# Rescheduling of the context copy, the block's last score half and the per-block finish in a hand-synchronised masked-attention kernel

A Trainium2 kernel in raw Bass, reviewed for correctness before it was run.

## The reference

~~~python
import numpy as np
import jax
import jax.numpy as jnp
def _softmax(x, axis=-1):
    return jax.nn.softmax(x, axis=axis)
def _gelu(x):
    return jax.nn.gelu(x, approximate=True)
def _silu(x):
    return jax.nn.silu(x)
def _sigmoid(x):
    return jax.nn.sigmoid(x)
def _layernorm(x, axis=-1, eps=1e-05):
    m = jnp.mean(x, axis=axis, keepdims=True)
    v = jnp.var(x, axis=axis, keepdims=True)
    return (x - m) / jnp.sqrt(v + eps)
def _scatter_add(tgt, idx, src, axis=0):
    return tgt.at[idx].add(src)
def _segment_sum(src, seg, n):
    return jax.ops.segment_sum(src, seg, n)
kernel_name = 'mk_rec_standalone_d1_rec_r8_fbc810'
def setup_inputs(seed: int=0):
    np.random.seed(seed)
    _w = jnp.asarray
    def _rec_inputs():
        import jax
        import jax.numpy as jnp
        _rk = jax.random.key(seed)
        r_target_key = -0.00154741 + 1.00114 * jax.random.normal(jax.random.fold_in(_rk, 1), (512, 64), jnp.float32)
        r_item_keys = -0.00010897 + 0.999902 * jax.random.normal(jax.random.fold_in(_rk, 2), (512, 200, 64), jnp.float32)
        r_item_values = 0.000157846 + 1.00013 * jax.random.normal(jax.random.fold_in(_rk, 3), (512, 200, 64), jnp.float32)
        r_mask = jax.random.randint(jax.random.fold_in(_rk, 4), (512, 200), 0, 2, jnp.int32)
        return (r_target_key, r_item_keys, r_item_values, r_mask)
    r_target_key, r_item_keys, r_item_values, r_mask = _rec_inputs()
    def _L0_rec_setup():
        import jax, jax.numpy as jnp
        import numpy as np
        B, L, D = (512, 200, 64)
        key = jax.random.key(seed)
        ks = jax.random.split(key, 7)
        target_key = jax.random.normal(ks[0], (B, D), dtype=jnp.float32)
        item_keys = jax.random.normal(ks[1], (B, L, D), dtype=jnp.float32)
        item_values = jax.random.normal(ks[2], (B, L, D), dtype=jnp.float32)
        mask = jax.random.randint(ks[3], (B, L), 0, 2, dtype=jnp.int32)
        scale = 1.0 / np.sqrt(D)
        W_target = jax.random.uniform(ks[4], (D, D), jnp.float32, -scale, scale)
        W_item = jax.random.uniform(ks[5], (D, D), jnp.float32, -scale, scale)
        W_value = jax.random.uniform(ks[6], (D, D), jnp.float32, -scale, scale)
        return {'target_key': target_key, 'item_keys': item_keys, 'item_values': item_values, 'mask': mask, 'W_target': W_target, 'W_item': W_item, 'W_value': W_value}
    _L0_rec_all = _L0_rec_setup()
    _L0_rec_in = {k: v for k, v in _L0_rec_all.items() if k in ('W_target', 'W_item', 'W_value')}
    del _L0_rec_all
    return {'r_target_key': r_target_key, 'r_item_keys': r_item_keys, 'r_item_values': r_item_values, 'r_mask': r_mask, 'L0_rec_W_target': _L0_rec_in['W_target'], 'L0_rec_W_item': _L0_rec_in['W_item'], 'L0_rec_W_value': _L0_rec_in['W_value']}
def reference(r_target_key, r_item_keys, r_item_values, r_mask, L0_rec_W_target, L0_rec_W_item, L0_rec_W_value):
    import jax
    import jax.numpy as jnp
    def _L0_rec_ref(target_key, item_keys, item_values, mask, W_target, W_item, W_value):
        import jax, jax.numpy as jnp
        import numpy as np
        B, L, D = (512, 200, 64)
        scaler = jnp.float32(D) ** 0.5
        q = target_key @ W_target.T
        k = jnp.einsum('bld,ed->ble', item_keys, W_item)
        v = jnp.einsum('bld,ed->ble', item_values, W_value)
        scores = jnp.einsum('bd,bld->bl', q, k) / scaler
        scores = scores + -100000000.0 * (1.0 - mask.astype(scores.dtype))
        w = jax.nn.softmax(scores, axis=1)
        return jnp.einsum('bl,bld->bd', w, v)
    y = _L0_rec_ref(r_target_key, r_item_keys, r_item_values, r_mask, L0_rec_W_target, L0_rec_W_item, L0_rec_W_value)
    return y
_drawn_inputs = setup_inputs
def setup_inputs(seed=0):
    import zlib
    import numpy as np
    out = dict(_drawn_inputs(seed))
    spreads = {}
    factors = {}
    for name, (base, spread) in spreads.items():
        noise = np.random.default_rng([zlib.crc32(name.encode()), seed]).standard_normal(out[name].shape)
        drawn = base * np.exp(spread * noise) if base else spread * noise
        out[name] = jnp.asarray(drawn.astype(out[name].dtype))
    for name, factor in factors.items():
        out[name] = (out[name] * factor).astype(out[name].dtype)
    return out
~~~

## The kernel before

This version deadlocked:

~~~text
DeadlockException: Deadlock detected!
simulate(): machine quiescent with 9 timeline(s) still parked — deadlock:
  core 0 I-1441: parked on DeviceAcquire { device: Engine { engine: PE, component: WAIT_STAGE }, role: OTHER, parts: DeviceParts { mask: 65535, mode: 0 } }
  core 0 I-1441: parked on SemWait { wait: SyncWait { sync_type: semaphore, id: 152, ant_name: Some("s_context"), wait_mode: sem_ge_imm, wait_value: Some(2), wait_reg: None }, receive_overhead_ns: 29 }
  core 0 I-1443: parked on DeviceAcquire { device: Engine { engine: PE, component: WAIT_STAGE }, role: OTHER, parts: DeviceParts { mask: 65535, mode: 0 } }
  core 0 I-2097: parked on SemWait { wait: SyncWait { sync_type: semaphore, id: 131, ant_name: Some("s_keys_b"), wait_mode: sem_ge_reg, wait_value: None, wait_reg: Some("SP_tmp_93") }, receive_overhead_ns: 0 }
  core 0 I-2117: parked on SemWait { wait: SyncWait { sync_type: semaphore, id: 154, ant_name: Some("s_result"), wait_mode: sem_ge_reg, wait_value: None, wait_reg: Some("Activation_Activation___fori_394_i_snap_397") }, receive_overhead_ns: 4 }
  core 0 I-316: parked on SemWait { wait: SyncWait { sync_type: semaphore, id: 145, ant_name: Some("s_exp"), wait_mode: sem_ge_reg, wait_value: None, wait_reg: Some("Pool_tmp_312") }, receive_overhead_ns: 8 }
  core 0 I-618: parked on SemWait { wait: SyncWait { sync_type: semaphore, id: 135, ant_name: Some("s_scored_b"), wait_mode: sem_ge_imm, wait_value: Some(16), wait_reg: None }, receive_overhead_ns: 11 }
[cut]
~~~

~~~python
from contextlib import ExitStack
import concourse.bass as bass
from concourse import mybir
ALU = mybir.AluOpType
ACT = mybir.ActivationFunctionType
F32 = mybir.dt.float32
AX_X = mybir.AxisListType.X
P = 128
CH = 8
TB = P // CH
BT = 8
GT = 4
GB = BT // GT
KILL = -1.0e38
MASKED = 1.0e8
def masked_attention_kernel(nc, target, keys, values, mask, w_target, w_item, w_value, out):
    B, L, D = keys.shape
    JL = L // CH
    NP = (JL + 1) // 2
    NS = 2 * NP
    NT = B // TB
    NBLK = NT // BT
    NPA = (NP + 1) // 2
    NPB = NP - NPA
    UB = BT * TB
    assert 2 * D == P and JL * CH == L and JL % 2 == 1 and NT % BT == 0 and UB == P and B <= 512
    pair_item = [min(2 * k, JL - 2) for k in range(NP)]
    keys_tiled = keys.rearrange("(t b) (c j) d -> t (b c) (j d)", b=TB, c=CH)
    values_tiled = values.rearrange("(t b) (c j) d -> t (b c) (j d)", b=TB, c=CH)
    mask_tiled = mask.rearrange("(t b) (c j) -> (b c) t j", b=TB, c=CH)
    out_blocks = out.rearrange("(n u) d -> n u d", u=UB)
    with ExitStack() as ctx:
        def sb(name, shape, dt=F32):
            return ctx.enter_context(nc.sbuf_tensor(name, shape, dt))
        def psum(name, shape):
            return ctx.enter_context(nc.psum_tensor(name, shape, F32))
        def sem(name):
            return ctx.enter_context(nc.semaphore(name))
        key_ring = sb("key_ring", [P, BT, JL * D])
        value_ring = sb("value_ring", [P, BT, JL * D])
        ident = sb("ident", [P, P])
        own_user = sb("own_user", [P, TB])
        ones = sb("ones", [P, 1])
        target_sb = sb("target_sb", [P, B // P, D])
        w_target_sb = sb("w_target_sb", [D, D])
        w_item_twice = sb("w_item_twice", [D, 2, D])
        w_value_twice = sb("w_value_twice", [D, 2, D])
        target_t = sb("target_t", [D, B])
        w_target_t = sb("w_target_t", [D, D])
        w_value_t = sb("w_value_t", [P, D])
        query_t = sb("query_t", [D, B])
        query_diag = sb("query_diag", [P, NT, 2, TB])
        mask_sb = sb("mask_sb", [P, NT, JL], mask.dtype)
        mask_bias = sb("mask_bias", [P, NT, NS])
        keys_t_a = sb("keys_t_a", [P, NPA * P])
        keys_t_b = sb("keys_t_b", [P, NPB * P])
        picked = sb("picked", [P, NS, TB])
        scores = sb("scores", [P, BT, NS])
        chunk_max = sb("chunk_max", [P, BT])
        user_max = sb("user_max", [GT, TB])
        user_max_rep = sb("user_max_rep", [GT, TB, CH])
        expd = sb("expd", [P, BT, NS])
        exp_sum = sb("exp_sum", [P, BT])
        weights_diag = sb("weights_diag", [P, BT, NS, TB])
        exp_sum_diag = sb("exp_sum_diag", [P, BT, TB])
        context_t = sb("context_t", [P, BT, TB])
        inv_sum = sb("inv_sum", [P, 1])
        result = sb("result", [P, D])
        ps_keys_a = psum("ps_keys_a", [P, 1024])
        ps_keys_b = psum("ps_keys_b", [P, 1024])
        ps_scores = psum("ps_scores", [P, 2, 512])
        ps_context = psum("ps_context", [P, 512])
        ps_misc = psum("ps_misc", [P, 512])
        ps_max_t = ps_misc[0:GT, 0:P]
        ps_max_back = ps_misc[:, P:P + GT]
        ps_sum = ps_misc[:, P + GT:P + GT + 1]
        ps_project = ps_misc[:, 192:192 + D]
        ps_w_target_t = ps_misc[0:D, 256:256 + D]
        ps_w_value_t = ps_misc[:, 320:320 + D]
        ps_target_t = ps_scores[0:D, 0, 0:B]
        ps_query_t = ps_scores[0:D, 1, 0:B]
        ps_query2 = ps_context[:, 0:B]
        context_cols = ps_context[:, 0:BT * 2 * TB].rearrange("p (s j b) -> p s j b", s=BT, j=2)
        s_targets = sem("s_targets")
        s_weights = sem("s_weights")
        s_mask = sem("s_mask")
        s_key = [sem(f"s_key{s}") for s in range(BT)]
        s_value = [sem(f"s_value{s}") for s in range(BT)]
        s_fill = sem("s_fill")
        s_ident = sem("s_ident")
        s_own = sem("s_own")
        s_zeroed = sem("s_zeroed")
        s_small_t = sem("s_small_t")
        s_small_t_copied = sem("s_small_t_copied")
        s_query = sem("s_query")
        s_query_copied = sem("s_query_copied")
        s_query2 = sem("s_query2")
        s_query_diag = sem("s_query_diag")
        s_mask_bias = sem("s_mask_bias")
        s_keys_a = sem("s_keys_a")
        s_keys_b = sem("s_keys_b")
        s_copied_a = sem("s_copied_a")
        s_copied_b = sem("s_copied_b")
        s_scored_a = sem("s_scored_a")
        s_scored_b = sem("s_scored_b")
        s_picked = sem("s_picked")
        s_scores = sem("s_scores")
        s_biased = sem("s_biased")
        s_chunk_max = sem("s_chunk_max")
        s_max_t = sem("s_max_t")
        s_user_max = sem("s_user_max")
        s_user_max_rep = sem("s_user_max_rep")
        s_max_back = sem("s_max_back")
        s_shifted = sem("s_shifted")
        s_exp = sem("s_exp")
        s_exp_sum = sem("s_exp_sum")
        s_spread = sem("s_spread")
        s_weighted = sem("s_weighted")
        s_sum_diag = sem("s_sum_diag")
        s_sum = sem("s_sum")
        s_inv_sum = sem("s_inv_sum")
        s_context = sem("s_context")
        s_project = sem("s_project")
        s_result = sem("s_result")
        s_stored = sem("s_stored")
        block = ctx.enter_context(nc.Block())
        @block.sync
        def _(sp):
            def load_key(i, s, first):
                if not first:
                    sp.wait_ge(s_keys_b, BT * (i - 1) + s + 1)
                sp.dma_start(key_ring[:, s, :], keys_tiled[i * BT + s]).then_inc(s_key[s], 16)
            def load_value(i, s, first):
                if not first:
                    sp.wait_ge(s_weighted, BT * (i - 1) + s + 1)
                sp.dma_start(value_ring[:, s, :], values_tiled[i * BT + s]).then_inc(s_value[s], 16)
            for s in range(BT):
                load_key(0, s, True)
            for s in range(BT):
                load_key(1, s, False)
                load_value(0, s, True)
            with sp.Fori(2, NBLK) as i:
                for s in range(BT):
                    load_key(i, s, False)
                    load_value(i - 1, s, False)
            for s in range(BT):
                load_value(NBLK - 1, s, False)
        @block.gpsimd
        def _(pool):
            nc.gpsimd.memset(ident[:], 0.0).then_inc(s_fill, 1)
            pool.wait_ge(s_fill, 1)
            nc.gpsimd.affine_select(out=ident[:], in_=ident[:], compare_op=ALU.not_equal, fill=1.0, base=0,
                                    pattern=[[-1, P]], channel_multiplier=1).then_inc(s_ident, 1)
            nc.gpsimd.memset(own_user[:], 1.0).then_inc(s_fill, 1)
            pool.wait_ge(s_fill, 2)
            nc.gpsimd.affine_select(out=own_user[:], in_=own_user[:], compare_op=ALU.is_ge, fill=0.0, base=0,
                                    pattern=[[-CH, TB]], channel_multiplier=1).then_inc(s_fill, 1)
            pool.wait_ge(s_fill, 3)
            nc.gpsimd.affine_select(out=own_user[:], in_=own_user[:], compare_op=ALU.is_ge, fill=0.0, base=CH - 1,
                                    pattern=[[CH, TB]], channel_multiplier=-1).then_inc(s_own, 1)
            pool.wait_ge(s_own, 1)
            def spread(i, s, first):
                if s % GT == 0:
                    pool.wait_ge(s_exp, GB * i + s // GT + 1)
                if not first:
                    pool.wait_ge(s_weighted, BT * (i - 1) + s + 1)
                nc.gpsimd.tensor_tensor(
                    weights_diag[:, s], expd[:, s, :].unsqueeze(2).to_broadcast([P, NS, TB]),
                    own_user[:].unsqueeze(1).to_broadcast([P, NS, TB]), ALU.mult).then_inc(s_spread, 1)
            for s in range(BT):
                spread(0, s, True)
            with pool.Fori(1, NBLK) as i:
                for s in range(BT):
                    spread(i, s, False)
        @block.scalar
        def _(act):
            act.dma_start(target_sb[:], target.rearrange("(n p) d -> p n d", p=P)).then_inc(s_targets, 16)
            act.dma_start(w_target_sb[:], w_target).then_inc(s_weights, 16)
            for j in range(2):
                act.dma_start(w_item_twice[:, j], w_item).then_inc(s_weights, 16)
                act.dma_start(w_value_twice[:, j], w_value).then_inc(s_weights, 16)
            act.dma_start(mask_sb[:], mask_tiled).then_inc(s_mask, 16)
            act.wait_ge(s_small_t, 1)
            nc.scalar.copy(target_t[:], ps_target_t).then_inc(s_small_t_copied, 1)
            act.wait_ge(s_query, 1)
            nc.scalar.mul(query_t[:], ps_query_t, float(D) ** -0.5).then_inc(s_query_copied, 1)
            def exponentials(g):
                act.wait_ge(s_shifted, g + 1)
            def step(i, s, first):
                t = BT * i + s
                act.wait_ge(s_keys_a, t + 1)
                if not (first and s == 0):
                    act.wait_ge(s_scored_a, t)
                nc.scalar.copy(keys_t_a[:], ps_keys_a[:, 0:NPA * P]).then_inc(s_copied_a, 1)
                if s == 2 and not first:
                    exp_group(GB * i - 1, GB - 1)
                if s == 2 + GT:
                    exp_group(GB * i, 0)
                act.wait_ge(s_keys_b, t + 1)
                if not (first and s == 0):
                    act.wait_ge(s_scored_b, t)
                nc.scalar.copy(keys_t_b[:], ps_keys_b[:, 0:NPB * P]).then_inc(s_copied_b, 1)
            def exp_group(g, half):
                act.wait_ge(s_shifted, g + 1)
                if half is not None:
                    pass
                rows = slice(half * GT, half * GT + GT)
                nc.scalar.activation(expd[:, rows, :], scores[:, rows, :], ACT.Exp).then_inc(s_exp, 1)
            def store(i):
                act.wait_ge(s_result, i + 1)
                act.dma_start(out_blocks[i], result[:]).then_inc(s_stored, 16)
            for s in range(BT):
                step(0, s, True)
            with act.Fori(1, NBLK) as i:
                for s in range(BT):
                    step(i, s, False)
                store(i - 1)
            exp_group(GB * NBLK - 1, GB - 1)
            store(NBLK - 1)
            act.wait_ge(s_stored, 16 * NBLK)
        @block.vector
        def _(dve):
            nc.vector.memset(ones[:], 1.0).then_inc(s_zeroed, 1)
            nc.vector.memset(query_diag[:], 0.0).then_inc(s_zeroed, 1)
            nc.vector.memset(mask_bias[:], KILL).then_inc(s_zeroed, 1)
            dve.wait_ge(s_small_t, 2)
            nc.vector.tensor_copy(w_target_t[:], ps_w_target_t).then_inc(s_small_t_copied, 1)
            nc.vector.tensor_copy(w_value_t[:], ps_w_value_t).then_inc(s_small_t_copied, 1)
            dve.wait_ge(s_query2, 1)
            dve.wait_ge(s_zeroed, 3)
            for j in range(2):
                half = slice(j * D, j * D + D)
                nc.vector.tensor_copy(query_diag[half, :, j, :],
                                      ps_query2[half, :].rearrange("p (t b) -> p t b", b=TB)).then_inc(s_query_diag, 1)
            dve.wait_ge(s_mask, 16)
            nc.vector.tensor_scalar(mask_bias[:, :, 0:JL - 1], mask_sb[:, :, 0:JL - 1], -1.0, MASKED,
                                    ALU.add, ALU.mult).then_inc(s_mask_bias, 1)
            nc.vector.tensor_scalar(mask_bias[:, :, NS - 1:NS], mask_sb[:, :, JL - 1:JL], -1.0, MASKED,
                                    ALU.add, ALU.mult).then_inc(s_mask_bias, 1)
            dve.wait_ge(s_own, 1)
            dve.wait_ge(s_mask_bias, 2)
            def pick_scores(i, s, first):
                t = BT * i + s
                dve.wait_ge(s_scored_b, t + 1)
                if not (first and s == 0):
                    dve.wait_ge(s_scores, t)
                products = ps_scores[:, s % 2, 0:NS * TB].rearrange("p (n b) -> p n b", b=TB)
                nc.vector.tensor_tensor(picked[:], products, own_user[:].unsqueeze(1).to_broadcast([P, NS, TB]),
                                        ALU.mult).then_inc(s_picked, 1)
                dve.wait_ge(s_picked, t + 1)
                nc.vector.tensor_reduce(scores[:, s, :], picked[:], AX_X, ALU.add).then_inc(s_scores, 1)
            def bias_and_chunk_max(i, h):
                g = GB * i + h
                rows = slice(h * GT, h * GT + GT)
                dve.wait_ge(s_scores, GT * (g + 1))
                nc.vector.tensor_tensor(scores[:, rows, :], scores[:, rows, :],
                                        mask_bias[:, bass.ds(g * GT, GT), :], ALU.add).then_inc(s_biased, 1)
                dve.wait_ge(s_biased, g + 1)
                nc.vector.tensor_reduce(chunk_max[:, rows], scores[:, rows, :], AX_X, ALU.max).then_inc(s_chunk_max, 1)
            def user_maxima(g):
                dve.wait_ge(s_max_t, g + 1)
                nc.vector.tensor_reduce(user_max[:], ps_max_t.rearrange("t (b c) -> t b c", c=CH), AX_X,
                                        ALU.max).then_inc(s_user_max, 1)
                dve.wait_ge(s_user_max, g + 1)
                nc.vector.tensor_copy(user_max_rep[:], user_max[:].unsqueeze(2).to_broadcast([GT, TB, CH])) \
                    .then_inc(s_user_max_rep, 1)
            def shift(g, h):
                rows = slice(h * GT, h * GT + GT)
                dve.wait_ge(s_max_back, g + 1)
                nc.vector.tensor_tensor(scores[:, rows, :], scores[:, rows, :],
                                        ps_max_back.unsqueeze(2).to_broadcast([P, GT, NS]),
                                        ALU.subtract).then_inc(s_shifted, 1)
            def sum_exponentials(g, h):
                rows = slice(h * GT, h * GT + GT)
                dve.wait_ge(s_exp, g + 1)
                nc.vector.tensor_reduce(exp_sum[:, rows], expd[:, rows, :], AX_X, ALU.add).then_inc(s_exp_sum, 1)
                dve.wait_ge(s_exp_sum, g + 1)
                nc.vector.tensor_tensor(exp_sum_diag[:, rows, :], exp_sum[:, rows].unsqueeze(2).to_broadcast([P, GT, TB]),
                                        own_user[:].unsqueeze(1).to_broadcast([P, GT, TB]),
                                        ALU.mult).then_inc(s_sum_diag, 1)
            def finish(i, first):
                dve.wait_ge(s_sum, i + 1)
                if not first:
                    dve.wait_ge(s_result, i)
                nc.vector.reciprocal(inv_sum[:], ps_sum).then_inc(s_inv_sum, 1)
                dve.wait_ge(s_weighted, BT * (i + 1))
                for j in range(2):
                    half = slice(j * D, j * D + D)
                    nc.vector.tensor_copy(context_t[half, :, :], context_cols[half, :, j, :]).then_inc(s_context, 1)
                dve.wait_ge(s_inv_sum, i + 1)
                dve.wait_ge(s_project, i + 1)
                if not first:
                    dve.wait_ge(s_stored, 16 * i)
                nc.vector.tensor_scalar(result[:], ps_project, inv_sum[:, 0:1], None, ALU.mult).then_inc(s_result, 1)
            def step(i, s, first):
                if s == 0 and not first:
                    user_maxima(GB * i - 1)
                if s == GT:
                    user_maxima(GB * i)
                pick_scores(i, s, first)
                if s == 1 and not first:
                    shift(GB * i - 1, GB - 1)
                if s == 1 + GT:
                    shift(GB * i, 0)
                if s == 3 and not first:
                    sum_exponentials(GB * i - 1, GB - 1)
                if s == 3 + GT:
                    sum_exponentials(GB * i, 0)
                if s % GT == GT - 1:
                    bias_and_chunk_max(i, s // GT)
            for s in range(BT):
                step(0, s, True)
            for s in range(BT):
                step(1, s, False)
            finish(0, True)
            with dve.Fori(2, NBLK) as i:
                for s in range(BT):
                    step(i, s, False)
                finish(i - 1, False)
            user_maxima(GB * NBLK - 1)
            shift(GB * NBLK - 1, GB - 1)
            sum_exponentials(GB * NBLK - 1, GB - 1)
            finish(NBLK - 1, False)
        @block.tensor
        def _(pe):
            pe.wait_ge(s_ident, 1)
            pe.wait_ge(s_targets, 16)
            for n in range(B // P):
                last = nc.tensor.transpose(ps_target_t[:, n * P:(n + 1) * P], target_sb[:, n, :], ident[:])
            last.then_inc(s_small_t, 1)
            pe.wait_ge(s_weights, 16 * 5)
            nc.tensor.transpose(ps_w_target_t, w_target_sb[:], ident[0:D, 0:D])
            nc.tensor.transpose(ps_w_value_t, w_value_twice[:].rearrange("e j d -> e (j d)"),
                                ident[0:D, 0:D]).then_inc(s_small_t, 1)
            pe.wait_ge(s_small_t_copied, 3)
            nc.tensor.matmul(ps_query_t, w_target_t[:], target_t[:], start=True, stop=True).then_inc(s_query, 1)
            pe.wait_ge(s_query_copied, 1)
            nc.tensor.matmul(ps_query2, w_item_twice[:].rearrange("e j d -> e (j d)"), query_t[:],
                             start=True, stop=True).then_inc(s_query2, 1)
            def transpose_keys(i, s, first, part):
                t = BT * i + s
                if part == 0:
                    pe.wait_ge(s_key[s], 16 * (i + 1))
                pairs, dst, copied, done = ((range(NPA), ps_keys_a, s_copied_a, s_keys_a),
                                            (range(NPA, NP), ps_keys_b, s_copied_b, s_keys_b))[part]
                if not (first and s == 0):
                    pe.wait_ge(copied, t)
                for n, k in enumerate(pairs):
                    c = pair_item[k] * D
                    last = nc.tensor.transpose(dst[:, n * P:(n + 1) * P], key_ring[:, s, c:c + P], ident[:])
                last.then_inc(done, 1)
            def score(i, s, first, part):
                t = BT * i + s
                pairs, src, copied, done = ((range(NPA), keys_t_a, s_copied_a, s_scored_a),
                                            (range(NPA, NP), keys_t_b, s_copied_b, s_scored_b))[part]
                pe.wait_ge(copied, t + 1)
                if part == 0:
                    if first and s == 0:
                        pe.wait_ge(s_query_diag, 2)
                    if not (first and s < 2):
                        pe.wait_ge(s_picked, t - 1)
                query = query_diag[:, t].rearrange("p j b -> p (j b)") if isinstance(t, int) else \
                    query_diag[:, bass.ds(t, 1)].rearrange("p t j b -> p (t j b)")
                for n, k in enumerate(pairs):
                    last = nc.tensor.matmul(ps_scores[:, s % 2, k * 2 * TB:(k + 1) * 2 * TB],
                                            src[:, n * P:(n + 1) * P], query, start=True, stop=True)
                last.then_inc(done, 1)
            def weigh_values(i, s, first, part):
                if part == 0:
                    pe.wait_ge(s_value[s], 16 * (i + 1))
                    pe.wait_ge(s_spread, BT * i + s + 1)
                    if s == 0 and not first:
                        pe.wait_ge(s_context, 2 * i)
                for k in (range(NPA), range(NPA, NP))[part]:
                    c = pair_item[k] * D
                    last = nc.tensor.matmul(
                        ps_context[:, s * 2 * TB:(s + 1) * 2 * TB], value_ring[:, s, c:c + P],
                        weights_diag[:, s, 2 * k:2 * k + 2, :].rearrange("p n b -> p (n b)"),
                        start=(k == 0), stop=(k == NP - 1))
                if part == 1:
                    last.then_inc(s_weighted, 1)
            def turn_maxima(g, h):
                pe.wait_ge(s_chunk_max, g + 1)
                nc.tensor.matmul(ps_max_t, chunk_max[:, h * GT:(h + 1) * GT], ident[:],
                                 start=True, stop=True).then_inc(s_max_t, 1)
            def turn_back(g):
                pe.wait_ge(s_user_max_rep, g + 1)
                nc.tensor.matmul(ps_max_back, user_max_rep[:].rearrange("t b c -> t (b c)"), ident[0:GT, 0:GT],
                                 start=True, stop=True).then_inc(s_max_back, 1)
            def finish(i):
                pe.wait_ge(s_sum_diag, GB * (i + 1))
                nc.tensor.matmul(ps_sum, exp_sum_diag[:].rearrange("p s b -> p (s b)"), ones[:],
                                 start=True, stop=True).then_inc(s_sum, 1)
                pe.wait_ge(s_context, 2 * (i + 1))
                nc.tensor.matmul(ps_project, context_t[:].rearrange("p s b -> p (s b)"), w_value_t[:],
                                 start=True, stop=True).then_inc(s_project, 1)
            def step(i, s, first):
                transpose_keys(i, s, first, 0)
                if s > 0:
                    score(i, s - 1, first, 1)
                elif not first:
                    score(i - 1, BT - 1, False, 1)
                if s == 1 and not first:
                    turn_back(GB * i - 1)
                if s == 1 + GT:
                    turn_back(GB * i)
                if not first:
                    weigh_values(i - 1, s, i is 1, 0)
                transpose_keys(i, s, first, 1)
                score(i, s, first, 0)
                if not first:
                    weigh_values(i - 1, s, i is 1, 1)
                if s == 0 and not first:
                    turn_maxima(GB * i - 1, GB - 1)
                if s == GT:
                    turn_maxima(GB * i, 0)
            for s in range(BT):
                step(0, s, True)
            for s in range(BT):
                step(1, s, False)
            finish(0)
            with pe.Fori(2, NBLK) as i:
                for s in range(BT):
                    step(i, s, False)
                finish(i - 1)
            score(NBLK - 1, BT - 1, False, 1)
            for s in range(BT):
                weigh_values(NBLK - 1, s, False, 0)
                weigh_values(NBLK - 1, s, False, 1)
                if s == 0:
                    turn_maxima(GB * NBLK - 1, GB - 1)
                if s == 1:
                    turn_back(GB * NBLK - 1)
            finish(NBLK - 1)
_INS = ["r_target_key", "r_item_keys", "r_item_values", "r_mask", "L0_rec_W_target", "L0_rec_W_item", "L0_rec_W_value"]
def kernel(**inputs):
    import numpy as np
    import concourse.bacc as bacc
    from concourse.bass_utils import run_bass_kernel_spmd
    nc = bacc.Bacc("TRN2", target_bir_lowering=False, num_devices=1)
    arrays, args = {}, []
    for name in _INS:
        a = np.ascontiguousarray(inputs[name])
        arrays[f"{name}_dram"] = a
        args.append(nc.dram_tensor(f"{name}_dram", a.shape, mybir.dt.from_np(a.dtype), kind="ExternalInput").ap())
    shape = inputs["r_target_key"].shape
    out = nc.dram_tensor("out_dram", shape, F32, kind="ExternalOutput").ap()
    masked_attention_kernel(nc, *args, out)
    r = run_bass_kernel_spmd(nc, [arrays], core_ids=[0])
    return r.results[0]["out_dram"]
~~~

## The change

The kernel computes target attention for 512 users in four blocks of eight 16-user tiles, software-pipelined over five engines with hand-written semaphores. This revision removes a cycle in which TensorE waited in `finish` for `s_context` while VectorE waited for the last `s_scored_b` of the same block. The second score half of tile 7 is now issued at the end of its own step. The context evacuation becomes `copy_context`, run by VectorE in step 7 before `pick_scores`, and an explicit `peeled` flag replaces `i is 1`.

~~~diff
--- before.py
+++ after.py
@@ -183,10 +183,8 @@
             act.wait_ge(s_small_t, 1)
             nc.scalar.copy(target_t[:], ps_target_t).then_inc(s_small_t_copied, 1)
             act.wait_ge(s_query, 1)
             nc.scalar.mul(query_t[:], ps_query_t, float(D) ** -0.5).then_inc(s_query_copied, 1)
-            def exponentials(g):
-                act.wait_ge(s_shifted, g + 1)
             def step(i, s, first):
                 t = BT * i + s
                 act.wait_ge(s_keys_a, t + 1)
                 if not (first and s == 0):
@@ -201,10 +199,8 @@
                     act.wait_ge(s_scored_b, t)
                 nc.scalar.copy(keys_t_b[:], ps_keys_b[:, 0:NPB * P]).then_inc(s_copied_b, 1)
             def exp_group(g, half):
                 act.wait_ge(s_shifted, g + 1)
-                if half is not None:
-                    pass
                 rows = slice(half * GT, half * GT + GT)
                 nc.scalar.activation(expd[:, rows, :], scores[:, rows, :], ACT.Exp).then_inc(s_exp, 1)
             def store(i):
                 act.wait_ge(s_result, i + 1)
@@ -277,17 +273,18 @@
                 dve.wait_ge(s_exp_sum, g + 1)
                 nc.vector.tensor_tensor(exp_sum_diag[:, rows, :], exp_sum[:, rows].unsqueeze(2).to_broadcast([P, GT, TB]),
                                         own_user[:].unsqueeze(1).to_broadcast([P, GT, TB]),
                                         ALU.mult).then_inc(s_sum_diag, 1)
-            def finish(i, first):
-                dve.wait_ge(s_sum, i + 1)
-                if not first:
-                    dve.wait_ge(s_result, i)
-                nc.vector.reciprocal(inv_sum[:], ps_sum).then_inc(s_inv_sum, 1)
+            def copy_context(i):
                 dve.wait_ge(s_weighted, BT * (i + 1))
                 for j in range(2):
                     half = slice(j * D, j * D + D)
                     nc.vector.tensor_copy(context_t[half, :, :], context_cols[half, :, j, :]).then_inc(s_context, 1)
+            def finish(i, first):
+                dve.wait_ge(s_sum, i + 1)
+                if not first:
+                    dve.wait_ge(s_result, i)
+                nc.vector.reciprocal(inv_sum[:], ps_sum).then_inc(s_inv_sum, 1)
                 dve.wait_ge(s_inv_sum, i + 1)
                 dve.wait_ge(s_project, i + 1)
                 if not first:
                     dve.wait_ge(s_stored, 16 * i)
@@ -296,8 +293,10 @@
                 if s == 0 and not first:
                     user_maxima(GB * i - 1)
                 if s == GT:
                     user_maxima(GB * i)
+                if s == BT - 1 and not first:
+                    copy_context(i - 1)
                 pick_scores(i, s, first)
                 if s == 1 and not first:
                     shift(GB * i - 1, GB - 1)
                 if s == 1 + GT:
@@ -319,8 +318,9 @@
                 finish(i - 1, False)
             user_maxima(GB * NBLK - 1)
             shift(GB * NBLK - 1, GB - 1)
             sum_exponentials(GB * NBLK - 1, GB - 1)
+            copy_context(NBLK - 1)
             finish(NBLK - 1, False)
         @block.tensor
         def _(pe):
             pe.wait_ge(s_ident, 1)
@@ -393,38 +393,37 @@
                                  start=True, stop=True).then_inc(s_sum, 1)
                 pe.wait_ge(s_context, 2 * (i + 1))
                 nc.tensor.matmul(ps_project, context_t[:].rearrange("p s b -> p (s b)"), w_value_t[:],
                                  start=True, stop=True).then_inc(s_project, 1)
-            def step(i, s, first):
+            def step(i, s, first, peeled):
                 transpose_keys(i, s, first, 0)
                 if s > 0:
                     score(i, s - 1, first, 1)
-                elif not first:
-                    score(i - 1, BT - 1, False, 1)
                 if s == 1 and not first:
                     turn_back(GB * i - 1)
                 if s == 1 + GT:
                     turn_back(GB * i)
                 if not first:
-                    weigh_values(i - 1, s, i is 1, 0)
+                    weigh_values(i - 1, s, peeled, 0)
                 transpose_keys(i, s, first, 1)
                 score(i, s, first, 0)
                 if not first:
-                    weigh_values(i - 1, s, i is 1, 1)
+                    weigh_values(i - 1, s, peeled, 1)
+                if s == BT - 1:
+                    score(i, s, first, 1)
                 if s == 0 and not first:
                     turn_maxima(GB * i - 1, GB - 1)
                 if s == GT:
                     turn_maxima(GB * i, 0)
             for s in range(BT):
-                step(0, s, True)
-            for s in range(BT):
-                step(1, s, False)
+                step(0, s, True, True)
+            for s in range(BT):
+                step(1, s, False, True)
             finish(0)
             with pe.Fori(2, NBLK) as i:
                 for s in range(BT):
-                    step(i, s, False)
+                    step(i, s, False, False)
                 finish(i - 1)
-            score(NBLK - 1, BT - 1, False, 1)
             for s in range(BT):
                 weigh_values(NBLK - 1, s, False, 0)
                 weigh_values(NBLK - 1, s, False, 1)
                 if s == 0:
~~~

## The check

The check is the build for the chip, then a run in the instruction-level simulator with its race detector on. The run must end, and the outputs must be finite and agree with the reference within bounds. The ways it can end:

A. it passes
B. a data race: two accesses to the same memory (SBUF, PSUM or DRAM) that nothing orders, a PSUM bank conflict among them
C. a semaphore race: a wait that different increments can meet, or an increment or clear that is not ordered with a wait and can change what the wait sees
D. deadlock or hang: instructions wait on each other for ever, whether the build finds the cycle, the simulator stops, or the run times out
E. NaN or inf turns up in an output or on the way
F. wrong values: finite, but they differ from the reference by more than the check allows
G. a read of memory that was never written or still holds another tile's data, or an access out of bounds
H. the build refuses the kernel: no space, an operand or instruction that the hardware rules do not allow, or a check of the builder such as low-precision accumulation
I. the chip stops the program with an error

## The review, before the run

Sizes: NP=13, NPA=7, NPB=6, NS=26, NT=32, NBLK=4, GB=2. PSUM uses 2+2+2+1+1 = 8 banks. SBUF is about 145 KB per partition. The previous version built and ran into block 1, and the edit adds no new instruction form.

**Deadlock.** For block 1, TensorE step(1,7) needs `s_copied_b` ≥ 16, `s_spread` ≥ 8, `s_copied_a` ≥ 16 and `s_picked` ≥ 14. None of these depends on VectorE step 7. It raises `s_weighted` to 8 and then `s_scored_b` to 16.
- VectorE then passes `copy_context(0)` and `pick_scores`.
- TensorE `finish(0)` gets `s_sum_diag` ≥ 2 from VectorE step(1,3) and `s_context` ≥ 2.
- ScalarE `store(0)` gets `s_result` ≥ 1.
- The maxima chain (chunk_max, max_t, user_max_rep, max_back, shifted, exp) closes in blocks 1 to 3 and in the tail. `weigh_values(3,0)` needs `s_context` ≥ 6, which step(3,7) supplies.

The old cycle is gone and no new one was found.

**Semaphores.** Repeated counters have one incrementing engine. Shared ones (`s_weights` 80, `s_small_t_copied` 3) are waited at their totals. Each ring slot has its own DMA semaphore. Safe.

**Safe buffers.**
- `key_ring` is reloaded after `s_keys_b`, and `value_ring` and `weights_diag` after `s_weighted`.
- `ps_scores` alternates banks under `s_picked >= t-1`.
- `scores` and `expd` rows are released through `s_exp`, `s_shifted` and the TensorE chain.
- `context_t` is rewritten only after VectorE waited for `s_project`.
- `ps_context` is guarded by `s_context`.

**`exp_sum_diag`, the least trustworthy place.** It is one buffer of eight rows with no second copy.
- TensorE `finish(i-1)` runs after step(i,7) and reads all of it: `nc.tensor.matmul(ps_sum, exp_sum_diag[:]...`. It needs rows 0–3 and 4–7 of block i-1. Its only wait for the operand is `pe.wait_ge(s_sum_diag, GB * (i + 1))`.
- VectorE step(i,7) runs `sum_exponentials(GB * i, 0)`, which writes rows 0–3 for block i. This precedes VectorE's own `finish(i-1)`, the only place that waits for `s_sum`.

In block 1, VectorE has waited for `s_weighted` ≥ 8, `s_scored_b` ≥ 16 and `s_exp` ≥ 3 before that write. TensorE raises the first two before its ps_sum matmul, and `s_exp` ≥ 3 comes from ScalarE step(1,6). In the other direction, TensorE waits only for `s_sum_diag` ≥ 2, met back in step(1,3). The read and the overwrite are therefore unordered.

The matmul probably wins in time, because VectorE first does a 416-element multiply and a reduce. Values would then look right, but no semaphore orders the pair. The earlier version stopped at `s_scored_b` ≥ 16, just before this write, so it never exercised the pair. Blocks 2 and 3 repeat it.

**`ps_misc` bank.** Formerly the reciprocal of `ps_sum` preceded the context copies, so `s_context` also ordered the `ps_project` matmul after it. With the copy hoisted, `nc.vector.reciprocal(inv_sum[:], ps_sum)` and the `ps_project` write share one bank with no order. In the tail, `copy_context(3)` is followed at once by the reciprocal, while TensorE is released by the same `s_context` = 8. The Trainium skill's PSUM page says TensorE and VectorE on one bank and quadrant at the same time raise a collision, even at different columns.

Also in the tail, `turn_maxima(7)` waits only for `s_chunk_max` ≥ 8. It can therefore meet VectorE's `finish(2)` reads in that bank. Inside the loop, ScalarE's `store` followed by its next `s_copied_a` closes this gap.

**Numerics.** The duplicate item 23 slot keeps KILL and exponentiates to 0. Masked items carry -1e8 as in the reference. Per-user maxima keep exp bounded. Each accumulation group in `ps_context` closes before the next opens.

A 0.05, B 0.88, C 0.01, D 0.02, E 0.005, F 0.02, G 0.005, H 0.005, I 0.005.
Forecast: B.

## The result

The version failed with a data race.

~~~text
RaceCondition: Single-core race (core 0)
WRITE(exp_sum_diag) without proper synchronization with prior op READ(exp_sum_diag) which is PE instruction #535, but this WRITE is only synchronized with PE instructions through #534.
Prior Instruction I-1446 :  PE Matmult wait:S[s_sum_diag]>=2 out=[dt.float32@ps_misc_set+132:[[512, 128], [1, 1]]] in=[dt.float32@ones_set:[[1, 128], [1, 1]], dt.float32@exp_sum_diag_set:[[128, 128], [1, 128]]] start_tensor_calc=True stop_tensor_calc=True tile_size=(128, 128) tile_position=(0, 0)  update:S[s_sum]++1
Current Instruction I-628 : DVE TensorTensor wait:S[s_exp_sum]>=3 out=[dt.float32@exp_sum_diag_set:[[128, 128], [1, 64]]] in=[dt.float32@exp_sum_set:[[8, 128], [1, 4], [0, 16]], dt.float32@own_user_set:[[16, 128], [0, 4], [1, 16]]] op=AluOpType.mult  update:S[s_sum_diag]++1
~~~

## The repair

A later version passed the same check. Against the failing version:

~~~diff
--- before.py
+++ after.py
@@ -266,35 +266,39 @@
                 nc.vector.tensor_tensor(scores[:, rows, :], scores[:, rows, :],
                                         ps_max_back.unsqueeze(2).to_broadcast([P, GT, NS]),
                                         ALU.subtract).then_inc(s_shifted, 1)
-            def sum_exponentials(g, h):
+            def sum_exponentials(g, h, after_sum):
                 rows = slice(h * GT, h * GT + GT)
                 dve.wait_ge(s_exp, g + 1)
                 nc.vector.tensor_reduce(exp_sum[:, rows], expd[:, rows, :], AX_X, ALU.add).then_inc(s_exp_sum, 1)
                 dve.wait_ge(s_exp_sum, g + 1)
+                if after_sum is not None:
+                    dve.wait_ge(s_sum, after_sum)
                 nc.vector.tensor_tensor(exp_sum_diag[:, rows, :], exp_sum[:, rows].unsqueeze(2).to_broadcast([P, GT, TB]),
                                         own_user[:].unsqueeze(1).to_broadcast([P, GT, TB]),
                                         ALU.mult).then_inc(s_sum_diag, 1)
+            def invert_sums(i, first):
+                dve.wait_ge(s_sum, i + 1)
+                if not first:
+                    dve.wait_ge(s_result, i)
+                nc.vector.reciprocal(inv_sum[:], ps_sum).then_inc(s_inv_sum, 1)
             def copy_context(i):
                 dve.wait_ge(s_weighted, BT * (i + 1))
                 for j in range(2):
                     half = slice(j * D, j * D + D)
                     nc.vector.tensor_copy(context_t[half, :, :], context_cols[half, :, j, :]).then_inc(s_context, 1)
             def finish(i, first):
-                dve.wait_ge(s_sum, i + 1)
-                if not first:
-                    dve.wait_ge(s_result, i)
-                nc.vector.reciprocal(inv_sum[:], ps_sum).then_inc(s_inv_sum, 1)
                 dve.wait_ge(s_inv_sum, i + 1)
                 dve.wait_ge(s_project, i + 1)
                 if not first:
                     dve.wait_ge(s_stored, 16 * i)
                 nc.vector.tensor_scalar(result[:], ps_project, inv_sum[:, 0:1], None, ALU.mult).then_inc(s_result, 1)
-            def step(i, s, first):
+            def step(i, s, first, peeled):
                 if s == 0 and not first:
                     user_maxima(GB * i - 1)
                 if s == GT:
                     user_maxima(GB * i)
                 if s == BT - 1 and not first:
+                    invert_sums(i - 1, peeled)
                     copy_context(i - 1)
                 pick_scores(i, s, first)
                 if s == 1 and not first:
@@ -302,23 +306,24 @@
                 if s == 1 + GT:
                     shift(GB * i, 0)
                 if s == 3 and not first:
-                    sum_exponentials(GB * i - 1, GB - 1)
+                    sum_exponentials(GB * i - 1, GB - 1, None)
                 if s == 3 + GT:
-                    sum_exponentials(GB * i, 0)
+                    sum_exponentials(GB * i, 0, None if first else i)
                 if s % GT == GT - 1:
                     bias_and_chunk_max(i, s // GT)
             for s in range(BT):
-                step(0, s, True)
-            for s in range(BT):
-                step(1, s, False)
+                step(0, s, True, True)
+            for s in range(BT):
+                step(1, s, False, True)
             finish(0, True)
             with dve.Fori(2, NBLK) as i:
                 for s in range(BT):
-                    step(i, s, False)
+                    step(i, s, False, False)
                 finish(i - 1, False)
             user_maxima(GB * NBLK - 1)
             shift(GB * NBLK - 1, GB - 1)
-            sum_exponentials(GB * NBLK - 1, GB - 1)
+            sum_exponentials(GB * NBLK - 1, GB - 1, None)
+            invert_sums(NBLK - 1, False)
             copy_context(NBLK - 1)
             finish(NBLK - 1, False)
         @block.tensor
@@ -379,19 +384,24 @@
                         start=(k == 0), stop=(k == NP - 1))
                 if part == 1:
                     last.then_inc(s_weighted, 1)
-            def turn_maxima(g, h):
+            def turn_maxima(g, h, results):
                 pe.wait_ge(s_chunk_max, g + 1)
+                if results is not None:
+                    pe.wait_ge(s_result, results)
                 nc.tensor.matmul(ps_max_t, chunk_max[:, h * GT:(h + 1) * GT], ident[:],
                                  start=True, stop=True).then_inc(s_max_t, 1)
             def turn_back(g):
                 pe.wait_ge(s_user_max_rep, g + 1)
                 nc.tensor.matmul(ps_max_back, user_max_rep[:].rearrange("t b c -> t (b c)"), ident[0:GT, 0:GT],
                                  start=True, stop=True).then_inc(s_max_back, 1)
-            def finish(i):
+            def sum_by_user(i, shifted):
                 pe.wait_ge(s_sum_diag, GB * (i + 1))
+                pe.wait_ge(s_shifted, shifted)
                 nc.tensor.matmul(ps_sum, exp_sum_diag[:].rearrange("p s b -> p (s b)"), ones[:],
                                  start=True, stop=True).then_inc(s_sum, 1)
+            def project(i):
                 pe.wait_ge(s_context, 2 * (i + 1))
+                pe.wait_ge(s_inv_sum, i + 1)
                 nc.tensor.matmul(ps_project, context_t[:].rearrange("p s b -> p (s b)"), w_value_t[:],
                                  start=True, stop=True).then_inc(s_project, 1)
             def step(i, s, first, peeled):
@@ -408,29 +418,32 @@
                 score(i, s, first, 0)
                 if not first:
                     weigh_values(i - 1, s, peeled, 1)
+                if s == 6 and not first:
+                    sum_by_user(i - 1, GB * i + 1)
                 if s == BT - 1:
                     score(i, s, first, 1)
                 if s == 0 and not first:
-                    turn_maxima(GB * i - 1, GB - 1)
+                    turn_maxima(GB * i - 1, GB - 1, None if peeled else i - 1)
                 if s == GT:
-                    turn_maxima(GB * i, 0)
+                    turn_maxima(GB * i, 0, None)
             for s in range(BT):
                 step(0, s, True, True)
             for s in range(BT):
                 step(1, s, False, True)
-            finish(0)
+            project(0)
             with pe.Fori(2, NBLK) as i:
                 for s in range(BT):
                     step(i, s, False, False)
-                finish(i - 1)
+                project(i - 1)
             for s in range(BT):
                 weigh_values(NBLK - 1, s, False, 0)
                 weigh_values(NBLK - 1, s, False, 1)
                 if s == 0:
-                    turn_maxima(GB * NBLK - 1, GB - 1)
+                    turn_maxima(GB * NBLK - 1, GB - 1, NBLK - 1)
                 if s == 1:
                     turn_back(GB * NBLK - 1)
-            finish(NBLK - 1)
+            sum_by_user(NBLK - 1, GB * NBLK)
+            project(NBLK - 1)
 _INS = ["r_target_key", "r_item_keys", "r_item_values", "r_mask", "L0_rec_W_target", "L0_rec_W_item", "L0_rec_W_value"]
 def kernel(**inputs):
     import numpy as np
~~~

## Why

The reported pair can be identified by its waits.

- **Write.** I-628 waits for `S[s_exp_sum]>=3`, so `g + 1` is 3 and `g` is 2. That is `sum_exponentials(GB * i, 0)` in VectorE step 7 of block 1. Its 64 elements per partition are rows 0–3 of 16 users each.
- **Read.** I-1446 waits for `S[s_sum_diag]>=2` and raises `s_sum`. That is the first matmul of TensorE `finish(0)`, which reads all 128 columns for block 0.

The instruction numbers agree with a count of TensorE instructions.
- The prologue has 8 (four target transposes, two weight transposes, two query matmuls).
- Block 0 has 8 × 26 + 2 = 210.
- Block 1 has 8 × (26 + 13) + 4 = 316.

These total 534, so #534 is the last matmul of `score(1, 7, ..., 1)` and #535 is the `ps_sum` matmul. VectorE's newest wait on TensorE before the write is `dve.wait_ge(s_scored_b, t + 1)` with value 16, which #534 raises. Hence "only synchronized with PE instructions through #534". The wait `s_exp` ≥ 3 comes from ScalarE step(1,6) and adds nothing later.

The change removed the order it had before. In the deadlocked version, TensorE ran `finish(0)` first and issued this score half in the next block's step 0. A VectorE that passed `s_scored_b` ≥ 16 would therefore have been behind the `ps_sum` matmul. That edge was also part of the cycle: TensorE stood at `s_context` in `finish` while VectorE stood at `s_scored_b` in step 7. Moving the half ahead of `finish` opened the cycle and dropped the only edge that held this write of `exp_sum_diag` behind the read. Nothing replaced it, because `s_sum` was waited for only in VectorE's `finish`, after the write.

The repair makes VectorE wait for `s_sum` before the write. It does so twice in step 7:
- `invert_sums(i - 1, peeled)` waits for `s_sum` ≥ i.
- Later in the same step, `dve.wait_ge(s_sum, after_sum)` waits for the same value.

The matmul itself raises `s_sum`, so this is a cure and not a silencing. By code order the second wait is already met. Either one alone would order the pair (not run).

`sum_by_user` at step 6 raises `s_sum` earlier, which shortens VectorE's wait. The reported pair does not require the move: TensorE step 7 needs nothing from VectorE step 7, so the wait could be met from `finish` too (not run).

Other lines concern the `ps_misc` bank, where the Trainium skill's PSUM page makes two engines in one bank and quadrant at the same time an error.
- `pe.wait_ge(s_inv_sum, i + 1)` in `project` orders the reciprocal before the `ps_project` write.
- `pe.wait_ge(s_shifted, shifted)` is needed because the moved matmul could meet VectorE's step-5 `shift`, which reads `ps_max_back`.
- The `s_result` wait in `turn_maxima` closes the tail, where `finish(2)` may still read `ps_project`. Inside the loop, ScalarE's `store` and next `s_copied_a` already give that order.

The `peeled` argument on VectorE only passes on the old `first` condition.

The run stopped at its first race. It does not settle whether the `ps_misc` pairs would have been reported next, or whether the `s_sum` wait alone would pass.

## On a chip

The hazard is real on a chip: the Trainium skill's page "Trainium Architecture — The Big Picture" says engines run in parallel and unsynchronised access to the same memory is a real hazard. By the code, TensorE's wait is long met and VectorE still has several operations to do, so the read would probably win and this pair would leave the values right; the unordered `ps_misc` accesses are a separate risk there. If the write won, denominators of block i-1 would silently take sums from block i; no hardware run is shown.

## The review in hindsight

The forecast was right, and the named place was the reported pair, down to the block and the row range. The deciding step was listing what VectorE had waited for before the write (`s_weighted` ≥ 8, `s_scored_b` ≥ 16, `s_exp` ≥ 3) and seeing that TensorE raises the first two before its `ps_sum` matmul. Checking the other direction, `s_sum_diag` ≥ 2 met in step(1,3), closed the argument.

One real flaw is in the sentence "The earlier version stopped at `s_scored_b` ≥ 16, just before this write, so it never exercised the pair." It suggests a fault that lay hidden all along. In that version's TensorE order, `finish(0)` came before the score half that raises `s_scored_b` to 16, so that wait did order the pair. The diff's two lines, the removed `elif not first` branch and the added `if s == BT - 1`, show the order being lost.

The `ps_misc` concerns were not reported by the run, but the repair adds waits at each of those places.

## What to carry to other kernels

When a deadlock is broken by moving an instruction across another on the same engine, list what its semaphore used to prove about everything it jumped over. Each buffer that relied on that proof needs another edge that covers it. For a single-copy buffer, find the wait that holds the next write behind the last read, and check that the reader itself, or an instruction on its engine that completes after it, raises that semaphore, directly or through a chain of waits, not an instruction issued before it.
